# A change to a kernel

A Trainium2 kernel in raw Bass. Each change is traced through the code before it is run; then its result is given, and at the end why.

## The inputs

From the reference program:

~~~python
kernel_name = 'mk_seq_preln_d1_jaxref_r8_412ad1'
_drawn_inputs = setup_inputs
def setup_inputs(seed: int=0):
    np.random.seed(seed)
    _w = jnp.asarray
    def _L0_attn_setup():
        import jax, jax.numpy as jnp
        import numpy as np
        HIDDEN = 256
        N_HEADS = 16
        HEAD_DIM = HIDDEN // N_HEADS
        def rotate_half(x):
            x1, x2 = jnp.split(x, 2, axis=-1)
            return jnp.concatenate([-x2, x1], axis=-1)
        key = jax.random.key(seed)
        k0, k1, k2, k3, k4 = jax.random.split(key, 5)
        B, S = (1, 256)
        scale = 1.0 / np.sqrt(HIDDEN)
        return {'hidden_states': jax.random.normal(k0, (B, S, HIDDEN), dtype=jnp.float32), 'Wq': jax.random.normal(k1, (HIDDEN, HIDDEN), dtype=jnp.float32) * scale, 'Wk': jax.random.normal(k2, (HIDDEN, HIDDEN), dtype=jnp.float32) * scale, 'Wv': jax.random.normal(k3, (HIDDEN, HIDDEN), dtype=jnp.float32) * scale, 'Wo': jax.random.normal(k4, (HIDDEN, HIDDEN), dtype=jnp.float32) * scale, 'gate': jnp.zeros((1, N_HEADS, 1, 1), dtype=jnp.float32)}
    _L0_attn_in = _L0_attn_setup()
    def _L0_ffn_setup():
        import jax, jax.numpy as jnp
        import numpy as np
        B, S, H, F, E, K = (2, 128, 256, 688, 8, 2)
        key = jax.random.key(seed)
        k0, k1, k2, k3, k4 = jax.random.split(key, 5)
        x = jax.random.normal(k0, (B, S, H), dtype=jnp.float32)
        router_w = jax.random.normal(k1, (E, H), dtype=jnp.float32) * 0.02
        gate_w = jax.random.normal(k2, (E, F, H), dtype=jnp.float32) * 0.02
        up_w = jax.random.normal(k3, (E, F, H), dtype=jnp.float32) * 0.02
        down_w = jax.random.normal(k4, (E, H, F), dtype=jnp.float32) * 0.02
        return {'x': x, 'router_w': router_w, 'gate_w': gate_w, 'up_w': up_w, 'down_w': down_w}
    _L0_ffn_in = _L0_ffn_setup()
    _d = {'L0_attn_hidden_states': _L0_attn_in['hidden_states'], 'L0_attn_Wq': _L0_attn_in['Wq'], 'L0_attn_Wk': _L0_attn_in['Wk'], 'L0_attn_Wv': _L0_attn_in['Wv'], 'L0_attn_Wo': _L0_attn_in['Wo'], 'L0_attn_gate': _L0_attn_in['gate'], 'L0_ffn_router_w': _L0_ffn_in['router_w'], 'L0_ffn_gate_w': _L0_ffn_in['gate_w'], 'L0_ffn_up_w': _L0_ffn_in['up_w'], 'L0_ffn_down_w': _L0_ffn_in['down_w']}
    _x0 = _d['L0_attn_hidden_states']
    _d['L0_attn_hidden_states'] = jax.random.normal(jax.random.fold_in(jax.random.key(seed), 1), (1, 1024, 256), dtype=_x0.dtype)
    del _x0
    return _d
def setup_inputs(seed=0):
    import zlib
    import numpy as np
    out = dict(_drawn_inputs(seed))
    spreads = {'L0_attn_gate': (0.0, 0.8)}
    factors = {'L0_ffn_router_w': 3.276,
     'L0_ffn_gate_w': 2.879,
     'L0_ffn_up_w': 2.855,
     'L0_ffn_down_w': 2.86}
    for name, (base, spread) in spreads.items():
        noise = np.random.default_rng([zlib.crc32(name.encode()), seed]).standard_normal(out[name].shape)
        drawn = base * np.exp(spread * noise) if base else spread * noise
        out[name] = jnp.asarray(drawn.astype(out[name].dtype))
    for name, factor in factors.items():
        out[name] = (out[name] * factor).astype(out[name].dtype)
    return out
~~~

## The kernel

This version passes the check below. Parts that the changes do not touch are left out, as marked.

~~~python
from contextlib import ExitStack
import concourse.bass as bass
from concourse import mybir
from concourse.alu_op_type import AluOpType as ALU
import numpy as np
ACT = mybir.ActivationFunctionType
F32, BF16, U32, I32 = mybir.dt.float32, mybir.dt.bfloat16, mybir.dt.uint32, mybir.dt.int32
AX = mybir.AxisListType
P = 128
T, H, NH = 1024, 256, 16
HD = H // NH
TT, HB = T // P, H // P
HALF = T // 2
E, F, K = 8, 688, 2
FB = [P, P, P, P, 88, 88]
FO = [sum(FB[:i]) for i in range(len(FB))]
FN = F // 2
NTILE = (K * T + E * (P - 1)) // P
EARLY = 2
PAIRS = (EARLY + NTILE - 1) // 2
NSLOT = (E * T) + P
ROW = H + 2
EPS = 1e-5
NQ = NH // 4
UNITS = 2 * NQ
STEPS = 32
GROUPS = 6
QPART = [0, 0, 1, 1, 0, 2]
KPART = [0, 1, 0, 1, 2, 0]
SROWS = GROUPS * HD
LEAD = 44
PEEL = 11
C_ID, C_MASK, C_TRI, C_LTI, C_J, C_IOTA = 0, 128, 256, 384, 448, 512
C_EVEN = C_IOTA + E
C_ROW0 = C_EVEN + PAIRS
C_PAD = C_ROW0 + NTILE + 1
C_TOK = C_PAD + 1
C_LIST = C_TOK + TT
C_TAU = C_LIST + E
NCONST = C_TAU + (NTILE + 1) * E
def constants():
    c = np.zeros((P, NCONST), np.float32)
    p = np.arange(P)
    c[:, C_ID:C_ID + P] = np.eye(P)
    c[:, C_MASK:C_MASK + P] = p[:, None] // HD == p[None] // HD
    c[:, C_TRI:C_TRI + P] = p[:, None] < p[None]
    e = np.arange(E)
    c[:, C_LTI:C_LTI + E * E] = (e[None] <= e[:, None]).reshape(-1)
    c[:, C_J:C_J + E * E] = np.tile(np.arange(T // P) * P, E)
    c[:, C_IOTA:C_IOTA + E] = e
    c[:, C_EVEN:C_EVEN + PAIRS] = 2 * np.arange(1, PAIRS + 1) + 1 - EARLY
    c[:, C_ROW0:C_ROW0 + NTILE + 1] = np.arange(NTILE + 1)
    c[:, C_PAD] = T + p
    c[:, C_TOK:C_TOK + TT] = np.arange(TT) * P + p[:, None]
    c[:, C_LIST:C_LIST + E] = e * T
    c[:, C_TAU:] = np.repeat(np.arange(NTILE + 1), E)
    inv_freq = np.float32(1) / np.float32(10000) ** (np.arange(0, H, 2, dtype=np.float32) / np.float32(H))
    angle = inv_freq[:, None] * np.arange(T, dtype=np.float32)[None]
    return c, np.stack([np.cos(angle), np.sin(angle)], 1).astype(np.float32)
def block_kernel(nc, x_d, w_d, rope_d, const_d, gate_d, router_d, gu_d, dn_d, out_d):
    ctx = ExitStack()
    with ctx:
        WORDS = 53200
        mem = ctx.enter_context(nc.sbuf_tensor("mem", [P, WORDS], F32))
        psum = ctx.enter_context(nc.psum_tensor("psum", [P, 8, 512], F32))
        def words(at, *shape, dt=F32, parts=P):
            n = int(np.prod(shape))
            v = mem[0:parts, at:at + (n if dt != BF16 else n // 2)]
            if dt != F32:
                v = v.bitcast(dt)
            names = "abcd"[:len(shape)]
            if len(shape) > 1:
                v = v.rearrange(f"p ({' '.join(names)}) -> p {' '.join(names)}",
                                **dict(zip(names, shape)))
            return v
        G = 0
        gu = words(G, E, HB, 2 * F)
        xn = words(G, TT, H)
        kfeat_tok = words(G, TT, H)
        xnT = words(G + 2048, HB, T)
        qfeat = words(G + 2048, HB, T)
        rope = words(G + 4096, 2, T)
        relu = words(G + 4096, HB, T)
        wqkv = words(G + 6144, 3, HB, H)
        kT = words(G + 7680, HB, T)
        qT = words(G + 9728, HB, T)
        parts = words(G + 11776, 2, 3, HB, T, dt=BF16)
        tmp = words(G + 17920, 4, HALF)
        kfeat = words(G + 19968, HB, T)
        late = G + (E - 1) * HB * 2 * F
        osb = words(late, 2, HALF)
        combT = words(late + 1024, HB, HALF)
        xn2T = words(late + 1024, HB, HALF)
        A = E * HB * 2 * F
        dn = words(A, len(FB), E, H)
        kst = words(A, NQ, 4, T, dt=BF16)
        qst = words(A + 8192, 4, 4, HALF, dt=BF16)
        prob = words(A + 12288, 8, HALF)
        resid = words(A + 12288, 2, HB, HALF)
        tmp_odd = words(A + 14336, 4, HALF)
        at = [A + 16384]
        def keep(*shape, dt=F32, parts=P):
            n = int(np.prod(shape))
            n = n if dt != BF16 else (n + 1) // 2
            v = words(at[0], *shape, dt=dt, parts=parts)
            at[0] += n
            return v
        x = keep(TT, H)
        b_v = at[0]
        v = keep(TT, HB, P + 8)
        vst = keep(2, TT, 4, 32)
        lin = keep(TT, H)
        b_end = at[0]
        comb = keep(4, H)
        wo = keep(HB, H)
        const = keep(NCONST)
        xn2 = keep(4, K, ROW)
        ident_b = keep(P, dt=BF16)
        state = keep(HB, P + 8)
        stat = keep(TT, 6)
        mv = keep(TT, 2)
        rstd = keep(TT)
        gate = keep(NH)
        gate_e = keep(NH)
        gate_1 = keep(NH)
        omg = keep(NH)
        half_c = keep(TT)
        gate_2 = keep(2, NH)
        lin_r = keep(3, 8)
        lin_g = keep(3, 8)
        den_r = keep(4, 4)
        den_g = keep(4, 4)
        mx = keep(2, 16)
        mhl = keep(2, 16, dt=BF16)
        mT = keep(P, dt=BF16, parts=32)
        router = keep(HB, E)
        lg = keep(4, E)
        top = keep(4, 8)
        topi = keep(4, 8, dt=U32)
        topf = keep(4, K)
        onehot = keep(K, 4, E)
        chosen = keep(TT, E, dt=BF16)
        tri_b = keep(P, dt=BF16)
        ones_b = keep(P, dt=BF16)
        pw_d = keep(4)
        pw_e = keep(4)
        pw_s = keep(4)
        cnt = keep(E)
        cmp = keep(E, E)
        tiles = keep(E)
        cum = keep(E)
        pos = keep(4, E)
        sel = keep(K, 4, E)
        slot_f = keep(K, 4)
        slot = keep(2, K, 4, dt=U32)
        tau = keep(NTILE + 1, E)
        tau_n = keep(NTILE + 1, E)
        ex_f = keep(NTILE + 1)
        ex_n = keep(NTILE + 1)
        ex_r = keep(NTILE + 1)
        ex_i = keep(EARLY + NTILE + 1, dt=I32)
        row_i = keep(EARLY + NTILE + 1, dt=I32)
        full = keep(E)
        cum_0 = keep(E)
        take = keep(E + 1)
        left_tiles = keep(E)
        delta = keep(E)
        tau_0 = keep(EARLY, E)
        ex_0 = keep(EARLY)
        even = keep(PAIRS)
# ... lines 171 to 176 left out
        at[0] = b_v
# ... lines 178 to 185 left out
        parts_d = nc.dram_tensor("parts_d", [2, 3, H, T], BF16).ap()
        xg_d = nc.dram_tensor("xg_d", [NSLOT, ROW], F32).ap()
        sum_d = nc.dram_tensor("sum_d", [T + P, H], F32).ap()
        def sem(name):
            return ctx.enter_context(nc.semaphore(name))
        x_in = [sem(f"x_in{i}") for i in range(4)]
        w_in = [sem(f"w_in{i}") for i in range(3)]
        rope_in, ident_in, const_in, gate_in, wo_in, router_in = (sem(n) for n in
            ("rope_in", "ident_in", "const_in", "gate_in", "wo_in", "router_in"))
        ones_set, kst_set, xg_set, xg_filled = (sem(n) for n in ("ones_set", "kst_set", "xg_set", "xg_filled"))
        identb_ready = sem("identb_ready")
        dve_step = sem("dve_step")
        var_ready, rstd_ready, xn_ready, xnT_ps, xnT_ready = (sem(n) for n in
            ("var_ready", "rstd_ready", "xn_ready", "xnT_ps", "xnT_ready"))
        qk_ps, rope_mul, rope_ready = sem("qk_ps"), sem("rope_mul"), sem("rope_ready")
        hi_ready, res_ready, mid_ready, lo_ready = (sem(n) for n in ("hi_ready", "res_ready", "mid_ready", "lo_ready"))
# ... lines 202 to 227 left out
        QK_IDX = [(0, 0), (0, 1), (1, 0), (1, 1)]
# ... lines 229 to 232 left out
        ALL = STEPS * UNITS
        def attention(eng, steps):
            for t in range(PEEL):
                steps(0, t)
            with eng.Fori(0, NQ // 2) as i:
                for t in range(PEEL, 2 * STEPS + PEEL):
                    steps(i, t)
            for t in range(PEEL, NQ * STEPS):
                steps(NQ // 2, t)
        LW = P + 8
        LIN = [list(range(g, min(g + 3, HB * TT))) for g in range(0, HB * TT, 3)]
        LIN_BANK = [4, 5, 6, 7, 6, 7]
        LIN_STEP = [29, 31, 33, 39, 41, 43]
        def bank(hf, idx):
            return (4, 0, 5, 4, 6, 4, 5, 6)[idx] if hf else 7
        LAST = STEPS * (UNITS - 1)
        def score_bank(n, t):
            return n % 4 if isinstance(n, int) and n >= LAST else 4 + t % 2
        POST = {NQ * STEPS + n: w for n, w in {
# ... lines 252 to 258 left out
        def place(i, t):
            return 2 * i + t // STEPS, t % STEPS, 2 * STEPS * i + t
        block = ctx.enter_context(nc.Block())
        @block.sync
        def _(sp):
# ... lines 264 to 271 left out
            def parts_out(i):
                w, hf = QK_IDX[i]
                for s, ready in enumerate((hi_ready, mid_ready, lo_ready)):
                    sp.wait_ge(ready, i + 1)
                    sp.dma_start(pv[w, s][:, :, cols(hf)], parts[:, w, s, :, cols(hf)]).then_inc(part_out[i][s], 16)
            def k_stack(qd, done):
                for g in range(GROUPS):
                    src = parts_d[0, KPART[g]].rearrange("(q j r) t -> q r j t", j=4, r=HD)[qd]
                    sp.dma_start(kst[g * HD:(g + 1) * HD, qd], src).then_inc(done, 16)
            def q_stack(qd, hf, sl, groups=range(GROUPS)):
                for g in groups:
                    src = parts_d[1, QPART[g]].rearrange("(q j r) t -> q r j t", j=4, r=HD)[qd]
                    sp.dma_start(qst[g * HD:(g + 1) * HD, sl], src[:, :, cols(hf)]).then_inc(q_in, 16)
            def max_rows(u, sl):
                sp.wait_ge(mT_ready, u + 1)
                for s in range(2):
                    dst = qst[SROWS + s:SROWS + s + 1, sl].rearrange("p j q -> p (j q)")
                    sp.dma_start(dst, mT[16 * s:16 * s + 16]).then_inc(mrow_in, 16)
            parts_out(0)
            parts_out(1)
            for i in range(2):
                for s in range(3):
                    sp.wait_ge(part_out[i][s], 16)
            k_stack(0, k0_in)
            parts_out(2)
            for s in range(3):
                sp.wait_ge(part_out[2][s], 16)
                q_stack(0, 0, 0, [g for g in range(GROUPS) if QPART[g] == s])
            for qd in range(1, NQ):
                k_stack(qd, k_in)
                sp.wait_ge(k_in, 16 * GROUPS * qd)
                sp.wait_ge(q_in, 16 * GROUPS * qd)
                q_stack(qd, 0, qd)
            parts_out(3)
            for s in range(3):
                sp.wait_ge(part_out[3][s], 16)
            max_rows(0, 0)
            max_rows(1, 1)
            with sp.Fori(1, NQ + 1) as u:
                sp.wait_ge(exp_ready, STEPS * u)
                sp.wait_ge(q_in, 16 * GROUPS * (u + 3))
                q_stack(u - 1, 1, (u + 3) % 4)
                max_rows(u + 1, (u + 1) % 4)
            for u in (UNITS - 2, UNITS - 1):
                max_rows(u, u % 4)
            def start_sum(hf):
                sp.wait_ge(x2_ready, 2 * hf + 2)
                sp.dma_start(sum_d[hf * HALF:(hf + 1) * HALF].rearrange("(n p) h -> p n h", p=P),
                             x[:, 4 * hf:4 * hf + 4]).then_inc(sum_init, 16)
            def load_xg(t, par):
                row = sp.value_load(row_i[0:1, bass.ts(t, 1)], min_val=0, max_val=E * T)
                sp.dma_start(xg[:, par], xg_d[bass.ds(row, P), :]).then_inc(xg_in[par], 16)
            start_sum(0)
            sp.dma_start(sum_d[T:], x[:, 0]).then_inc(sum_init, 16)
            sp.wait_ge(v_staged, UNITS)
            sp.wait_ge(early_ready, 2)
            sp.wait_ge(scattered[0], 16 * K * 4)
            for t in range(EARLY):
                load_xg(t, t)
            start_sum(1)
            sp.wait_ge(scattered[1], 16 * K * 4)
            sp.wait_ge(expert_ready, 2)
            pairs = sp.value_load(pairs_i[0:1, 0:1], min_val=1, max_val=PAIRS)
            left = sp.value_load(pairs_i[0:1, 1:2], min_val=0, max_val=1)
            with sp.Fori(0, PAIRS) as i:
                with sp.If_lt(sp.to_reg(i), pairs):
                    for r in (1, 2):
                        t = 2 * i + r
                        sp.wait_ge(xgT_ready, t)
                        load_xg(t + 1, (r + 1) % 2)
            sp.wait_ge(y_added, 32 * pairs + 16 * left + 16)
            sp.dma_start(out_d.rearrange("o (p n) h -> p (o n h)", p=P),
                         sum_d[0:T].rearrange("(p n) h -> p (n h)", p=P)).then_inc(out_done, 16)
            sp.wait_ge(out_done, 16)
        @block.gpsimd
        def _(pool):
            pool.memset(half_c, -0.5).then_inc(ones_set, 1)
            pool.memset(v[:, :, :, P:].rearrange("p n b c -> p (n b) c"), 1.0).then_inc(ones_set, 1)
            pool.memset(vst.rearrange("p a n j c -> p (a n j c)"), 1.0).then_inc(ones_set, 1)
            pool.wait_ge(ones_set, 3)
            def reciprocal_root(c, n):
                pool.wait_ge(var_ready, n)
                nc.gpsimd.tensor_tensor(rstd[:, c], rstd[:, c], half_c[:, c], ALU.pow).then_inc(rstd_ready, 1)
            for g in range(4):
                reciprocal_root(slice(2 * g, 2 * g + 2), g + 1)
            two = float(np.array(0xBF80BF80, np.uint32).view(np.float32))
            pool.wait_ge(rstd_ready, 4)
            pool.memset(mem[SROWS:SROWS + 2, A:A + 2 * NQ * T], two).then_inc(kst_set, 1)
            pool.wait_ge(kst_set, 1)
            for i, (w, hf) in enumerate(QK_IDX):
                o, c = (kT, qT)[w], cols(hf)
                pool.wait_ge(rope_mul, i + 1)
                m = (tmp, tmp_odd)[i % 2]
                nc.gpsimd.tensor_tensor(o[:, 0, c], m[:, 0], m[:, 1], ALU.subtract)
                nc.gpsimd.tensor_tensor(o[:, 1, c], m[:, 2], m[:, 3], ALU.add).then_inc(rope_ready, 1)
            tv = tmp.rearrange("p (b h) c -> p b (h c)", b=HB)
            for i, dst in enumerate((kfeat, qfeat)):
                pool.wait_ge(relu_ready, i + 1)
                pool.wait_ge(nexp_ready, i + 1)
                if i == 1:
                    pool.wait_ge(v_ps, 4)
                nc.gpsimd.tensor_tensor(dst, relu, tv, ALU.add).then_inc(feat_ready, 1)
            def stage_v(u, sl, qd):
                c = qd % 2 * 4 * HD
                src = v[:, :, qd // 2, c:c + 4 * HD].rearrange("p n (j c) -> p n j c", c=HD)
                nc.gpsimd.tensor_copy(vst[:, sl, :, :, 0:HD], src).then_inc(v_staged, 1)
            pool.wait_ge(v_ready, 4)
            stage_v(0, 0, 0)
            stage_v(1, 1, 1)
            pool.wait_ge(xg_set, 1)
            pool.wait_ge(lin_ps, len(LIN))
            for i in range(4):
                for s in range(3):
                    pool.wait_ge(part_out[i][s], 16)
            def fill(lo, hi):
                pool.dma_start(xg_d[lo:hi].rearrange("(n p) h -> p n h", p=P),
                               xn2[:, 0, 0:1].to_broadcast([P, (hi - lo) // P, ROW])).then_inc(xg_filled, 16)
            for e in range(E):
                for m in range(2):
                    pool.wait_ge(av_ps, 4 * (e - e % 2) + 2 * (e % 2) + m + 1)
                    if m == 0:
                        fill(e * T, (e + 1) * T)
                    elif e < E - 1:
                        pool.dma_start(gu[:, e], gu_d[:, e]).then_inc(gu_in, 16)
                    else:
                        fill(E * T, NSLOT)
                if e in (2, 4, 6):
                    u = e // 2 + 1
                    stage_v(u, u % 2, u % NQ)
            pool.wait_ge(av_ps, 8 * NQ)
            stage_v(NQ + 1, (NQ + 1) % 2, 1)
            def scatter(hf):
                pool.wait_ge(slot_ready, hf + 1)
                for n in range(4):
                    for k in range(K):
                        pool.indirect_dma_start(
                            out=xg_d, out_offset=bass.IndirectOffsetOnAxis(ap=slot[:, hf, k, n:n + 1], axis=0),
                            in_=xn2[:, n, k], in_offset=None).then_inc(scattered[hf], 16)
            reciprocal_root(slice(0, 4), 5)
            for u in (UNITS - 2, UNITS - 1):
                pool.wait_ge(av_ps, 8 * (u - 1))
                stage_v(u, u % 2, u % NQ)
            pool.wait_ge(xg_filled, 16 * (E + 1))
            scatter(0)
            pool.wait_ge(sct_ps, ALL)
            for c, (o, n) in enumerate(zip(FO, FB)):
                pool.dma_start(dn[0:n, c], dn_d[o:o + n]).then_inc(dn_in, 16)
            reciprocal_root(slice(4, 8), 6)
            pool.wait_ge(lg_ps, 2)
            pool.dma_start(gu[:, E - 1], gu_d[:, E - 1]).then_inc(gu_in, 16)
            scatter(1)
            pool.wait_ge(sum_init, 48)
            def add_y(t, par):
                pool.wait_ge(y_added, 16 * t)
                pool.wait_ge(y_ready, t + 1)
                pool.sem_inc(y_taken, 1)
                pool.indirect_dma_start(
                    out=sum_d, out_offset=bass.IndirectOffsetOnAxis(ap=meta_y[:, par, 1:2], axis=0),
                    in_=yt[:, par], in_offset=None, compute_op=ALU.add).then_inc(y_added, 16)
            pool.wait_ge(expert_ready, 2)
            pairs = pool.value_load(pairs_i[0:1, 0:1], min_val=1, max_val=PAIRS)
# ... lines 433 to 478 left out
            def turned_copy(hf, n):
                if n < 2:
                    act.wait_ge(combT_ps, 2 * hf + n + 1)
                    nc.scalar.copy(combT[:, n], psum[:, bank(hf, n)]).then_inc(combT_ready, 1)
                else:
                    act.wait_ge(xn2T_ps, 2 * hf + n - 1)
                    nc.scalar.copy(xn2T[:, n - 2], psum[:, bank(hf, n + 2)]).then_inc(xn2T_ready, 1)
            def second_exp(hf):
                act.wait_ge(top_ready, hf + 1)
                nc.scalar.activation(pw_e, pw_d, ACT.Exp).then_inc(pexp_ready, 1)
            def osb_copy(u, par):
                act.wait_ge(av_ps, 8 * u + 8)
                nc.scalar.copy(osb[:, par], psum[:, 6]).then_inc(osb_ready, 1)
            def steps(i, t):
                u, r, n = place(i, t)
                if t % 4 == 0 and t >= 8:
                    act.wait_ge(av_ps, 16 * i + t // 4 - 1)
                act.wait_ge(sct_ps, n + 1)
                nc.scalar.activation(prob[:, t % 8], psum[:, score_bank(n, t)], ACT.Exp,
                                     scale=HD ** -0.5).then_inc(exp_ready, 1)
                if r == 3 and t > 3:
                    osb_copy(u - 1, (t // STEPS - 1) % 2)
                if isinstance(n, int) and n in POST:
                    hf, f, k = POST[n]
                    if f == "copy":
                        turned_copy(hf, k)
                    if f == "top":
                        second_exp(0)
            attention(act, steps)
            osb_copy(UNITS - 1, 1)
            turned_copy(1, 1)
            turned_copy(1, 2)
            turned_copy(1, 3)
            second_exp(1)
            def silu(t, par):
                act.wait_ge(gu_ps, t + 1)
                nc.scalar.activation(act_g[:, par].rearrange("p (b c) -> p b c", b=2),
                                     psum[:, 0:2, 0:FN], ACT.Silu).then_inc(silu_ready, 1)
            def weigh(t, par):
                act.wait_ge(y_ps, t + 1)
                nc.scalar.activation(yt[:, par], psum[:, 6, 0:H], ACT.Copy,
                                     scale=meta_y[:, par, 0:1].bitcast(F32)).then_inc(y_ready, 1)
            silu(0, 0)
            act.wait_ge(expert_ready, 2)
            pairs = act.value_load(pairs_i[0:1, 0:1], min_val=1, max_val=PAIRS)
            left = act.value_load(pairs_i[0:1, 1:2], min_val=0, max_val=1)
            with act.Fori(0, PAIRS) as i:
                with act.If_lt(act.to_reg(i), pairs):
                    for r in (1, 2):
                        t = 2 * i + r
                        silu(t, r % 2)
                        act.wait_ge(y_added, 32 * i)
                        weigh(t - 1, (r + 1) % 2)
            with act.If(left):
                silu(2 * pairs + 1, 1)
            act.wait_ge(y_added, 32 * pairs)
            weigh(2 * pairs, 0)
            with act.If(left):
                weigh(2 * pairs + 1, 1)
        @block.vector
        def _(dve):
            V = nc.vector
            chain = [0]
            def link(ins):
                chain[0] += 1
                ins.then_inc(dve_step, 1)
                dve.wait_ge(dve_step, chain[0])
            def spreads(lo, hi):
                for n in range(lo, hi):
                    ins = V.bn_aggr(mv[:, n], stat[:, n])
                link(ins)
                V.tensor_scalar(rstd[:, lo:hi], mv[:, lo:hi, 1], EPS, None, ALU.add).then_inc(var_ready, 1)
            def normalise(i):
                dve.wait_ge(rstd_ready, i + 1)
                for n in (2 * i, 2 * i + 1):
                    V.tensor_scalar(xn[:, n], x[:, n], mv[:, n, 0:1], rstd[:, n:n + 1],
                                    ALU.subtract, ALU.mult).then_inc(xn_ready, 1)
            for i in range(4):
                dve.wait_ge(x_in[i], 16)
                for n in (2 * i, 2 * i + 1):
                    ins = V.bn_stats(stat[:, n], x[:, n])
                link(ins)
                spreads(2 * i, 2 * i + 2)
                if i:
                    normalise(i - 1)
            normalise(3)
            dve.wait_ge(ident_in, 16)
            dve.wait_ge(const_in, 16)
            V.tensor_copy(ident_b, ident).then_inc(identb_ready, 1)
            V.tensor_copy(tri_b, const[:, C_TRI:C_TRI + P])
            V.memset(ones_b, 1.0)
            V.memset(xn2[:, 0, 0, 0:H + 1], 0.0)
            V.tensor_copy(xn2[:, 0, 0, H + 1:ROW].bitcast(U32), const[:, C_PAD:C_PAD + 1]).then_inc(xg_set, 1)
            dve.wait_ge(gexp_ready, 1)
            link(V.tensor_scalar(gate_1, gate_e, 1.0, None, ALU.add))
            link(V.reciprocal(gate, gate_1))
            for k in range(2):
                V.tensor_copy(gate_2[:, k], gate)
            link(V.tensor_tensor(omg, gate, gate_e, ALU.mult))
            dve.wait_ge(rope_in, 16)
            def split(i):
                w, hf = QK_IDX[i]
                dve.wait_ge(hi_ready, i + 1)
                V.tensor_tensor(resid[:, i % 2], (kT, qT)[w][:, :, cols(hf)], parts[:, w, 0, :, cols(hf)],
                                ALU.subtract).then_inc(res_ready, 1)
                dve.wait_ge(mid_ready, i + 1)
                V.tensor_tensor(parts[:, w, 2, :, cols(hf)], resid[:, i % 2], parts[:, w, 1, :, cols(hf)],
                                ALU.subtract).then_inc(lo_ready, 1)
            for i, (w, hf) in enumerate(QK_IDX):
                c, b = cols(hf), 4 + 2 * (i % 2)
                dve.wait_ge(qk_ps, i + 1)
                if i >= 2:
                    dve.wait_ge(rope_ready, i - 1)
                m = (tmp, tmp_odd)[i % 2]
                V.tensor_tensor(m[:, 0], psum[:, b], rope[:, 0, c], ALU.mult)
                V.tensor_tensor(m[:, 1], psum[:, b + 1], rope[:, 1, c], ALU.mult)
                V.tensor_tensor(m[:, 2], psum[:, b + 1], rope[:, 0, c], ALU.mult)
                V.tensor_tensor(m[:, 3], psum[:, b], rope[:, 1, c], ALU.mult).then_inc(rope_mul, 1)
                if i:
                    split(i - 1)
            split(3)
            def score_side(i, t):
                u, s, _ = place(i, t)
                par, k, pair = t // STEPS % 2, s // 2, STEPS * i + t // 2
                if s % 2:
                    dve.wait_ge(sc_ps, pair + 1)
                    V.tensor_reduce(mx[:, par, k:k + 1], banks(2 * (k % 2), 2), AX.X, ALU.max).then_inc(max_ready, 1)
                if s == STEPS - 1:
                    dve.wait_ge(max_ready, pair + 1)
                    V.tensor_copy(mhl[:, 0], mx[:, par]).then_inc(mhl_ready, 1)
                    dve.wait_ge(mhl_ready, 2 * u + 1)
                    V.tensor_tensor(mhl[:, 1], mx[:, par], mhl[:, 0], ALU.subtract).then_inc(mhl_ready, 1)
                if s == 5 and t > 5:
                    max_turned(u - 1)
            def max_turned(u):
                dve.wait_ge(mT_ps, u + 1)
                dve.wait_ge(mrow_in, 32 * u)
                V.tensor_copy(mT, psum[0:32, 7, 0:P // 2].bitcast(BF16)).then_inc(mT_ready, 1)
            tv = tmp.rearrange("p (b h) c -> p b (h c)", b=HB)
            def minimum(i):
                dve.wait_ge(rope_ready, 4)
                if i == 1:
                    dve.wait_ge(feat_ready, 1)
                V.tensor_scalar(tv, (kT, qT)[i], 0.0, None, ALU.min).then_inc(neg_ready, 1)
            def mask_state():
                dve.wait_ge(st_ps, 4)
                src = psum[:, 4, 0:HB * LW].rearrange("p (b c) -> p b c", b=HB)
                mask = const[:, C_MASK:C_MASK + P]
                V.tensor_tensor(state[:, :, 0:P], src[:, :, 0:P], mask.unsqueeze(1).to_broadcast([P, HB, P]), ALU.mult)
                V.tensor_tensor(state[:, :, P:], src[:, :, P:], mask[:, 0:P:HD].unsqueeze(1).to_broadcast([P, HB, 8]),
                                ALU.mult).then_inc(st_ready, 1)
            def lin_scale(j):
                g0, m = LIN[j][0], len(LIN[j])
                dve.wait_ge(lin_ps, j + 1)
                src = psum[:, LIN_BANK[j], 0:m * LW].rearrange("p (g c) -> p g c", g=m)
                link(V.reciprocal(lin_r[:, 0:m], src[:, :, P:]))
                g = gate_2.rearrange("p a (b h) -> p (a b) h", h=8)[:, g0 % HB:g0 % HB + m]
                link(V.tensor_tensor(lin_g[:, 0:m], lin_r[:, 0:m], g, ALU.mult))
                V.tensor_tensor(lin.rearrange("p n (b h c) -> p (n b) h c", b=HB, c=HD)[:, g0:g0 + m],
                                src[:, :, 0:P].rearrange("p g (h c) -> p g h c", c=HD),
                                lin_g[:, 0:m].unsqueeze(3).to_broadcast([P, m, 8, HD]), ALU.mult).then_inc(lin_ready, 1)
# ... lines 640 to 663 left out
            def add_x(hf, n):
                dve.wait_ge(wo_ps, 2 * hf + n + 1)
                c = slice(4 * hf + 2 * n, 4 * hf + 2 * n + 2)
                V.tensor_tensor(x[:, c], x[:, c], psum[:, bank(hf, 2 + n)].rearrange("p (n c) -> p n c", n=2),
                                ALU.add).then_inc(x2_ready, 1)
                dve.wait_ge(x2_ready, 2 * hf + n + 1)
                for m in range(c.start, c.stop):
                    ins = V.bn_stats(stat[:, m], x[:, m])
                if n == 1:
                    link(ins)
            def second_norm(hf):
                dve.wait_ge(rstd_ready, 5 + hf)
                if hf:
                    dve.wait_ge(scattered[0], 16 * K * 4)
                else:
                    dve.wait_ge(xg_filled, 16 * (E + 1))
                for k in range(K):
                    for n in range(4):
                        m = 4 * hf + n
                        V.tensor_scalar(xn2[:, n, k, 0:H], x[:, m], mv[:, m, 0:1], rstd[:, m:m + 1],
                                        ALU.subtract, ALU.mult).then_inc(xn2_ready, 1)
# ... lines 685 to 716 left out
            def early_tiles():
                but_last = const[:, C_LTI + (E - 2) * E:C_LTI + (E - 1) * E]
                link(V.tensor_copy(cnt, psum[:, 7, 4 * E:5 * E]))
                link(V.scalar_tensor_tensor(out=full, in0=cnt, scalar=float(P), in1=but_last,
                                            op0=ALU.is_ge, op1=ALU.mult))
                link(V.tensor_tensor(cmp, full.unsqueeze(1).to_broadcast([P, E, E]),
                                     const[:, C_LTI:C_LTI + E * E].rearrange("p (e j) -> p e j", e=E), ALU.mult))
                link(V.tensor_reduce(cum_0, cmp, AX.X, ALU.add))
                V.memset(take[:, E:], 0.0)
                V.scalar_tensor_tensor(out=take[:, 0:E], in0=cum_0, scalar=float(EARLY), in1=full,
                                       op0=ALU.is_le, op1=ALU.mult)
                link(V.tensor_tensor(tau_0, cum_0.unsqueeze(1).to_broadcast([P, EARLY, E]),
                                     const[:, C_TAU:C_TAU + EARLY * E].rearrange("p (n e) -> p n e", e=E), ALU.is_le))
                link(V.tensor_reduce(ex_0, tau_0, AX.X, ALU.add))
                V.tensor_scalar(ex_i[:, 0:EARLY], ex_0, float(E - 2), None, ALU.min).then_inc(early_ready, 1)
                V.tensor_scalar(row_i[:, 0:EARLY], ex_0, float(T), None, ALU.mult).then_inc(early_ready, 1)
            def steps(i, t):
                u, r, n = place(i, t)
# ... lines 735 to 754 left out
            def xgT_copy(t, par):
                dve.wait_ge(xgT_ps, t + 1)
                V.tensor_copy(meta[:, par], xg[:, par, H:ROW].bitcast(U32))
                V.tensor_copy(xgT[:, par], psum[:, 7, 0:HB * P].rearrange("p (b c) -> p b c", b=HB)).then_inc(xgT_ready, 1)
# ... lines 759 to 773 left out
            link(V.tensor_reduce(tiles, cmp, AX.X, ALU.add))
            V.scalar_tensor_tensor(out=delta, in0=take[:, 1:E + 1], scalar=float(TT), in1=tiles,
                                   op0=ALU.add, op1=ALU.subtract)
            link(V.tensor_tensor(left_tiles, tiles, take[:, 0:E], ALU.subtract))
# ... lines 778 to 784 left out
            link(V.scalar_tensor_tensor(out=left_f, in0=pairs_f, scalar=-2.0, in1=cum[:, E - 1:E],
                                        op0=ALU.mult, op1=ALU.add))
            V.tensor_scalar(pairs_i[:, 1:2], left_f, float(EARLY - 1), None, ALU.add)
            link(V.tensor_tensor(tau, cum.unsqueeze(1).to_broadcast([P, NTILE + 1, E]),
                                 const[:, C_TAU:].rearrange("p (n e) -> p n e", e=E), ALU.is_le))
            V.tensor_reduce(ex_f, tau, AX.X, ALU.add)
            link(V.tensor_tensor(tau_n, tau, delta.unsqueeze(1).to_broadcast([P, NTILE + 1, E]), ALU.mult))
            link(V.tensor_reduce(ex_n, tau_n, AX.X, ALU.add))
            V.tensor_scalar(ex_i[:, EARLY:], ex_f, float(E - 1), None, ALU.min).then_inc(expert_ready, 1)
            link(V.scalar_tensor_tensor(out=ex_r, in0=ex_n, scalar=take[:, 0:1], in1=const[:, C_ROW0:C_ROW0 + NTILE + 1],
                                        op0=ALU.add, op1=ALU.add))
            V.tensor_scalar(row_i[:, EARLY:], ex_r, float(P), float(E * T), ALU.mult, ALU.min).then_inc(expert_ready, 1)
            def hidden(t, par):
                dve.wait_ge(silu_ready, t + 1)
                V.tensor_tensor(hid[:, par].rearrange("p (b c) -> p b c", b=2),
                                act_g[:, par].rearrange("p (b c) -> p b c", b=2),
                                psum[:, 2:4, 0:FN], ALU.mult).then_inc(hid_ready, 1)
            def hidT_copy(t, par):
                dve.wait_ge(hidT_ps, t + 1)
                V.tensor_copy(hidT[:, par, 0:4], psum[:, 4].rearrange("p (c t) -> p c t", c=4))
                V.tensor_copy(hidT[0:FB[4], par, 4:6], psum[0:FB[4], 5, 0:2 * P].rearrange("p (c t) -> p c t", c=2)
                              ).then_inc(hidT_ready, 1)
# ... lines 807 to 811 left out
            def take_meta(t, par):
                dve.wait_ge(y_added, 16 * (t - 1))
                dve.wait_ge(xgT_ready, t + 1)
                V.tensor_copy(meta_y[:, par], meta[:, par])
# ... lines 816 to 828 left out
        def _(pe):
            def mm(*a, **k):
                return nc.tensor.matmul(*a, **k)
# ... lines 832 to 857 left out
            def lin_turn(b, g):
                pe.wait_ge(feat_ready, 1)
                pe.wait_ge(rope_mul, 4)
                for n in range(4):
                    ins = nc.tensor.transpose(psum[:, 4 + 2 * b + g, n * P:(n + 1) * P],
                                              kfeat[:, b, (4 * g + n) * P:(4 * g + n + 1) * P], ident)
                ins.then_inc(kft_ps, 1)
            def lin_state(b, g):
                pe.wait_ge(kft_ready, 2 * b + g + 1)
                pe.wait_ge(ones_set, 2)
                for n in range(4 * g, 4 * g + 4):
                    ins = mm(psum[:, 4, b * LW:(b + 1) * LW], kfeat_tok[:, n, b * P:(b + 1) * P], v[:, n, b],
                             start=(n == 0), stop=(n == TT - 1))
                ins.then_inc(st_ps, 1)
# ... lines 872 to 884 left out
            def score(i, t):
# ... lines 886 to 891 left out
                if kh == 0 and t >= 4:
                    pe.wait_ge(max_ready, pair - 1)
                ins = mm(psum[:, 2 * (k % 2) + kh], qst[0:SROWS, u % 4, j, qb * P:(qb + 1) * P],
                         kst[0:SROWS, u % NQ, j, cols(kh)], start=True, stop=True)
                if kh:
                    ins.then_inc(sc_ps, 1)
            def turn_max(u, first=False):
                pe.wait_ge(mhl_ready, 2 * u + 2)
                nc.tensor.transpose(psum[0:32, 7, 0:P // 2].bitcast(BF16),
                                    mhl.rearrange("p s k -> p (s k)"), ident_b).then_inc(mT_ps, 1)
            def score_t(i, t):
# ... lines 903 to 910 left out
                elif t >= 2:
                    pe.wait_ge(exp_ready, n - 1)
                mm(psum[:, score_bank(n, t)], kst[0:SROWS + 2, u % NQ, j, kb * P:(kb + 1) * P],
                   qst[0:SROWS + 2, u % 4, j], start=True, stop=True).then_inc(sct_ps, 1)
            def product(i, g):
                u, kb = 2 * i + g // 8, g % 8
                pe.wait_ge(exp_ready, 2 * STEPS * i + 4 * g + 4)
                if kb == 0:
                    if g:
                        pe.wait_ge(osb_ready, u)
                    pe.wait_ge(v_staged, u + 1)
                for j in range(4):
                    ins = mm(psum[32 * j:32 * j + 32, 6], vst[:, g // 8 % 2, kb, j], prob[:, (4 * g + j) % 8],
                             start=(kb == 0), stop=(kb == 7), skip_group_check=True)
                ins.then_inc(av_ps, 1)
            def turn_o(u, par):
                pe.wait_ge(osb_ready, u + 1)
                pe.wait_ge(mT_ready, u + 2 if not isinstance(u, int) else min(u + 2, UNITS))
                if isinstance(u, int) and u == NQ:
                    pe.wait_ge(x2_ready, 2)
                if isinstance(u, int) and u == NQ + 1:
                    pe.wait_ge(slot_ready, 1)
                for b in range(4):
                    ins = nc.tensor.transpose(psum[:, 7, b * P:(b + 1) * P], osb[:, par, b * P:(b + 1) * P], ident)
                ins.then_inc(oT_ps, 1)
            def project(hf, k, blocks):
                for n in range(2):
                    for b in blocks:
                        ins = mm(psum[:, bank(hf, 2 + k), n * H:(n + 1) * H],
                                 combT[:, b, (2 * k + n) * P:(2 * k + n + 1) * P], wo[:, b],
                                 start=(n == b == 0), stop=(b == HB - 1), skip_group_check=True)
                return ins
            def post(hf, f, k):
                if f == "combT":
                    if hf:
                        pe.wait_ge(oT_read, 4 * (NQ + 2 * k + 2))
                        pe.wait_ge(exp_ready, LAST)
                    else:
                        pe.wait_ge(oT_read, 4 * NQ)
                        if k:
                            pe.wait_ge(combT_ready, 1)
                    for n in range(4):
                        ins = nc.tensor.transpose(psum[:, bank(hf, k), n * P:(n + 1) * P],
                                                  comb[:, n, k * P:(k + 1) * P], ident)
                    ins.then_inc(combT_ps, 1)
                if f == "wo":
                    blocks = range(HB) if not hf else (0,)
                    pe.wait_ge(combT_ready, 2 * hf + len(blocks))
                    pe.wait_ge(wo_in, 16)
                    if k and not hf:
                        pe.wait_ge(mT_ready, NQ + 2)
                    ins = project(hf, k, blocks)
                    if not hf:
                        ins.then_inc(wo_ps, 1)
                if f == "xn2T":
                    b = k - 2
                    pe.wait_ge(xn2_ready, 8 * hf + 4)
                    if not hf:
                        pe.wait_ge(xn2T_ready, 1) if b else pe.wait_ge(oT_read, 4 * (NQ + 1))
                    for n in range(4):
                        ins = nc.tensor.transpose(psum[:, bank(hf, 4 + b), n * P:(n + 1) * P],
                                                  xn2[:, n, 0, b * P:(b + 1) * P], ident)
                    ins.then_inc(xn2T_ps, 1)
                if f == "logits":
                    pe.wait_ge(xn2T_ready, 2 * hf + 2)
                    pe.wait_ge(router_in, 16)
                    for n in range(4):
                        for b in range(HB):
                            ins = mm(psum[:, bank(hf, 6), n * E:(n + 1) * E], xn2T[:, b, n * P:(n + 1) * P],
                                     router[:, b], start=(b == 0), stop=(b == HB - 1))
                    ins.then_inc(lg_ps, 1)
                if f == "rank":
                    if not hf:
                        pe.wait_ge(mT_ready, NQ + 3)
                    pe.wait_ge(chosen_ready, hf + 1)
                    o = psum[:, bank(hf, 7), 0:4 * E]
                    c = chosen[:, 4 * hf:4 * hf + 4].rearrange("p n e -> p (n e)")
                    mm(o, tri_b, c, start=True, stop=False)
                    for n in range(4 * hf + 3):
                        m = max(n - 4 * hf + 1, 0)
                        ins = mm(o[:, m * E:].rearrange("p (n e) -> p n e", e=E), ones_b,
                                 chosen[:, n:n + 1].to_broadcast([P, 4 - m, E]), start=False,
                                 stop=(n == 4 * hf + 2))
                    o = psum[:, 4, 0:E] if hf else psum[:, 7, 4 * E:5 * E]
                    for n in range(4 * hf + 4):
                        ins = mm(o, ones_b, chosen[:, n], start=(n == 0), stop=(n == 4 * hf + 3))
                    ins.then_inc(rank_ps, 1)
            pe.wait_ge(kst_set, 1)
            pe.wait_ge(identb_ready, 1)
            pe.wait_ge(v_ready, 4)
            pe.wait_ge(k0_in, 16 * GROUPS)
            for s in range(LEAD):
                score(0, s)
                if s in (11, 13, 15, 17):
                    lin_turn((s - 11) // 4, (s - 11) // 2 % 2)
                if s in (19, 21, 23, 25):
                    lin_state((s - 19) // 4, (s - 19) // 2 % 2)
                if s == 35:
                    pe.wait_ge(kft_ready, 4)
                    turn_max(0)
                if s in LIN_STEP:
                    lin_out(LIN_STEP.index(s))
            pe.wait_ge(lin_ready, 2)
            pe.wait_ge(ones_set, 3)
            def steps(i, t):
                u, r, n = place(i, t)
                score_t(i, t)
                if not (isinstance(n, int) and n + LEAD >= ALL):
                    score(i, t + LEAD)
                if t == 4:
                    pe.wait_ge(lin_ready, 5)
                if t % 4 == 1 and t > 1:
                    product(i, t // 4 - 1)
                if r == 8 and t > 8:
                    turn_o(u - 1, (t // STEPS - 1) % 2)
                if (t + LEAD) % STEPS == 3:
                    m = 2 * i + (t + LEAD) // STEPS - 1
                    if not (isinstance(n, int) and n + LEAD > ALL + 3):
                        pe.wait_ge(oT_read, 4 * (m - 1))
                        pe.wait_ge(lin_ready, 6)
                        if isinstance(m, int) and m == NQ + 1:
                            pe.wait_ge(x2_ready, 1)
                        if isinstance(m, int) and m == NQ + 2:
                            pe.wait_ge(lg_read, 1)
                        turn_max(m)
                if isinstance(n, int) and n in POST:
                    post(*POST[n])
            def load_expert(t):
                return pe.value_load(ex_i[0:1, bass.ts(t, 1)], min_val=0, max_val=E - 1)
            def columns(par, e, chunks):
                for c in chunks:
                    for b in range(HB):
                        ins = mm(psum[:, c, 0:FN], xgT[:, par, b], gu[:, e, b, c * FN:(c + 1) * FN],
                                 start=(b == 0), stop=(b == HB - 1))
                return ins
            def gate_up(t, par, e):
                pe.wait_ge(xgT_ready, t + 1)
                pe.wait_ge(hid_ready, t)
                columns(par, e, range(4)).then_inc(gu_ps, 1)
            def turn_x(par, loads):
                pe.wait_ge(xg_in[par], 16 * loads)
                for b in range(HB):
                    ins = nc.tensor.transpose(psum[:, 7, b * P:(b + 1) * P], xg[:, par, b * P:(b + 1) * P], ident)
                ins.then_inc(xgT_ps, 1)
            attention(pe, steps)
            product(NQ // 2, NQ * STEPS // 4 - 1)
            pe.wait_ge(oT_read, 4 * (UNITS - 1))
            turn_o(UNITS - 1, 1)
            post(1, "combT", 1)
            turn_x(0, 1)
            pe.wait_ge(combT_ready, 4)
            for k in range(2):
                project(1, k, (1,)).then_inc(wo_ps, 1)
            pe.wait_ge(xgT_ready, 1)
            turn_x(1, 1)
            pe.wait_ge(early_ready, 2)
            pe.wait_ge(gu_in, 16 * (E - 1))
            e0 = load_expert(0)
            columns(0, e0, (0, 1))
            post(1, "xn2T", 2)
            post(1, "xn2T", 3)
# ... lines 1072 to 1075 left out
            def turn_hidden(t, par):
                pe.wait_ge(hid_ready, t + 1)
                for c, (o, n) in enumerate(zip(FO, FB)):
                    ins = nc.tensor.transpose(psum[0:n, 4 + c // 4, (c % 4) * P:(c % 4 + 1) * P],
                                              hid[:, par, o:o + n], ident)
                ins.then_inc(hidT_ps, 1)
            def down(t, par, e):
                pe.wait_ge(hidT_ready, t + 1)
                pe.wait_ge(y_ready, t)
                for c, n in enumerate(FB):
                    ins = mm(psum[:, 6, 0:H], hidT[0:n, par, c], dn[0:n, c, e], start=(c == 0),
                             stop=(c == len(FB) - 1))
                ins.then_inc(y_ps, 1)
# ... lines 1089 to 1113 left out
def kernel(**inputs):
    from concourse import bacc
    from concourse.bass_utils import run_bass_kernel_spmd
    f = {n.removeprefix("L0_"): np.asarray(a) for n, a in inputs.items()}
    rows = lambda w: w.T.reshape(HB, P, -1).transpose(1, 0, 2)
    weights = np.stack([rows(f[n]) for n in ("attn_Wk", "attn_Wq", "attn_Wv", "attn_Wo")], 1)
    gate_up = np.concatenate([f["ffn_gate_w"], f["ffn_up_w"]], 1)
    const, rope = constants()
    arrays = {
# ... lines 1123 to 1130 left out
    }
    arrays = {n: np.ascontiguousarray(a) for n, a in arrays.items()}
    nc = bacc.Bacc("TRN2", target_bir_lowering=False, num_devices=1)
    args = [nc.dram_tensor(n, a.shape, mybir.dt.from_np(a.dtype), kind="ExternalInput").ap()
            for n, a in arrays.items()]
    args.append(nc.dram_tensor("out", [1, T, H], F32, kind="ExternalOutput").ap())
# ... lines 1137 to 1139 left out
~~~

## The check

Each version is built for the chip and then run in the instruction-level simulator with its race detector on. The run must end, and the outputs must be finite and agree with the reference within bounds. A version can fail by a data race, a semaphore race, a deadlock, NaN or inf, wrong values, a read of memory that it has not written, or a refusal by the build. The simulator fills memory that was never written with NaN and refuses most reads of bytes that still belong to an earlier tile.

## Change 1, to the kernel above

~~~diff
--- before.py
+++ after.py
@@ -30,6 +30,7 @@
 SROWS = GROUPS * HD
 LEAD = 44
 PEEL = 11
+MINUS_ONES = float(np.array(0xBF80BF80, np.uint32).view(np.float32))
 C_ID, C_MASK, C_TRI, C_LTI, C_J, C_IOTA = 0, 128, 256, 384, 448, 512
 C_EVEN = C_IOTA + E
 C_ROW0 = C_EVEN + PAIRS
@@ -95,6 +96,7 @@
         dn = words(A, len(FB), E, H)
         kst = words(A, NQ, 4, T, dt=BF16)
         qst = words(A + 8192, 4, 4, HALF, dt=BF16)
+        max_ones = mem[SROWS:SROWS + 2, A:A + 2 * NQ * T]
         prob = words(A + 12288, 8, HALF)
         resid = words(A + 12288, 2, HB, HALF)
         tmp_odd = words(A + 14336, 4, HALF)
@@ -349,15 +351,13 @@
             pool.memset(v[:, :, :, P:].rearrange("p n b c -> p (n b) c"), 1.0).then_inc(ones_set, 1)
             pool.memset(vst.rearrange("p a n j c -> p (a n j c)"), 1.0).then_inc(ones_set, 1)
             pool.wait_ge(ones_set, 3)
+            pool.memset(max_ones[:, NQ * T:], MINUS_ONES).then_inc(ones_set, 1)
+            pool.wait_ge(ones_set, 4)
             def reciprocal_root(c, n):
                 pool.wait_ge(var_ready, n)
                 nc.gpsimd.tensor_tensor(rstd[:, c], rstd[:, c], half_c[:, c], ALU.pow).then_inc(rstd_ready, 1)
             for g in range(4):
                 reciprocal_root(slice(2 * g, 2 * g + 2), g + 1)
-            two = float(np.array(0xBF80BF80, np.uint32).view(np.float32))
-            pool.wait_ge(rstd_ready, 4)
-            pool.memset(mem[SROWS:SROWS + 2, A:A + 2 * NQ * T], two).then_inc(kst_set, 1)
-            pool.wait_ge(kst_set, 1)
             for i, (w, hf) in enumerate(QK_IDX):
                 o, c = (kT, qT)[w], cols(hf)
                 pool.wait_ge(rope_mul, i + 1)
@@ -553,6 +553,7 @@
                 for n in (2 * i, 2 * i + 1):
                     V.tensor_scalar(xn[:, n], x[:, n], mv[:, n, 0:1], rstd[:, n:n + 1],
                                     ALU.subtract, ALU.mult).then_inc(xn_ready, 1)
+            V.memset(max_ones[:, 0:NQ * T], MINUS_ONES).then_inc(kst_set, 1)
             for i in range(4):
                 dve.wait_ge(x_in[i], 16)
                 for n in (2 * i, 2 * i + 1):
@@ -996,6 +997,7 @@
                         ins = mm(o, ones_b, chosen[:, n], start=(n == 0), stop=(n == 4 * hf + 3))
                     ins.then_inc(rank_ps, 1)
             pe.wait_ge(kst_set, 1)
+            pe.wait_ge(ones_set, 4)
             pe.wait_ge(identb_ready, 1)
             pe.wait_ge(v_ready, 4)
             pe.wait_ge(k0_in, 16 * GROUPS)
~~~

### Trace

1. The hunks in order:
   - A module constant `MINUS_ONES` replaces the local `two`.
   - A view `max_ones` is made over partitions 96 to 97, words A to A+8192.
   - Pool gains a memset of `max_ones[:, NQ * T:]` with a fourth increment of `ones_set` and a wait for 4. It loses the memset of the whole range and the waits `rstd_ready` 4 and `kst_set` 1.
   - Vector gains a memset of `max_ones[:, 0:NQ * T]` that increments `kst_set`.
   - PE gains `pe.wait_ge(ones_set, 4)`.

2. Do the two memsets cover what one did? NQ * T = 4 * 1024 = 4096 words. Vector writes words A to A+4096 and Pool writes A+4096 to A+8192. `kst` holds 4*4*1024 bf16, which is 8192 words from A. One `qd` takes 4*1024 bf16 = 2048 words, so Vector fills qd 0 and 1 and Pool fills qd 2 and 3. The halves touch without overlap and leave no hole before `qst` at A+8192.

3. Is the value the same? 0xBF80BF80 viewed as float32 is a finite number, kept exactly in a Python float and written back as fp32. Each half word is bf16 -1.0, as before. `np` is imported before the constant, and the printed uses of `two` are gone. Both engines may write SBUF, the view is F32 with a 4-byte-aligned start, and partition 96 begins a quadrant. Neither memset has an input, so the Trainium skill's hang condition for a Vector instruction with two SBUF inputs in different quadrants cannot name it.

4. Both memsets now start near the beginning. Could another early tenant hold rows 96 to 97 of these words? A = 8*2*1376 = 22016. `kfeat` starts at 19968 and has 2048 words, so it ends at 22016 exactly. `tmp` ends at 19968. `resid` starts at A+12288, `tmp_odd` at A+14336, and `x` at A+16384. Only `kst` and `dn` share the words.

5. Do the `k_stack` DMAs meet the memsets? They write `kst[g * HD:(g + 1) * HD, qd]` for g = 0 to 5, partitions 0 to 95. The first is 0 to 15 and the last is 80 to 95. `max_rows` does write rows 96 and 97, but in `qst`, from A+8192. Neither DMA shares a byte with a memset.

6. Who reads the rows first? `score` takes `kst[0:SROWS, ...]`, 96 partitions. `score_t` takes `kst[0:SROWS + 2, ...]`, and PE runs it only inside `attention(pe, steps)`. Some lines of `score_t` are left out, but the waits precede the whole loop. `pe.wait_ge(kst_set, 1)` stands for Vector's half, and its only printed increment is on that memset. `pe.wait_ge(ones_set, 4)` stands for Pool's half. At u % NQ = 0 or 1 the first wait matters, at 2 or 3 the second. Both increments ride on the writing instruction.

7. Can `ones_set` reach 4 too early or confuse an older wait? Pool issues three increments, waits for 3, then issues the fourth. A value of 4 therefore requires all four memsets. PE waits for 4 first, and its later waits for 2 in `lin_state` and 3 before `steps` are already true. Pool's wait for 3 cannot be met by the fourth increment, which comes after it.

8. What did the removed waits guard? `rstd_ready` 4 was followed by Pool's memset, which reads no `rstd`. Vector's `normalise(i)` still waits for `rstd_ready` i + 1. The next Pool work is `pool.wait_ge(rope_mul, i + 1)` and writes of `kT` or `qT` from `tmp` or `tmp_odd`, inputs that Vector completed. The second use of `rstd[:, 0:4]` waits for `var_ready` 5. Vector reaches its fifth increment only after `normalise` saw all four `rstd_ready` increments, so the old Pool writes are finished.

9. The later overwrite is `pool.dma_start(dn[0:n, c], ...)`, which covers 128 partitions, rows 96 and 97 included. Pool no longer observes `kst_set` itself, and Vector's memset is now foreign to it. The DMA follows `pool.wait_ge(sct_ps, ALL)`. Those PE increments come after both PE waits of step 6, so Vector's memset, Pool's memset and the last `kst` reads all precede the DMA.

10. Can any wait hang? Vector's memset waits for nothing and leaves `chain` alone, since it increments `kst_set` and not `dve_step`. Pool's fourth memset waits only for Pool's own three. Its neighbours touch `half_c`, `v`, `vst` and `rstd`, and Vector's next instruction reads `x` and writes `stat`, all elsewhere. If the two engines contend for the shared port, one blocks for a while, which costs time only.

11. No fault remains. The riskiest new access is Vector's early write of `kst` rows that Pool's `dn` DMA later overwrites. It is closed by `pool.wait_ge(sct_ps, ALL)` behind `pe.wait_ge(kst_set, 1)`. The Pool half is closed for its readers by `pe.wait_ge(ones_set, 4)`. The forecast is that the version passes.

Verdict before the run: it passes the check (chance of passing: 95 in 100).

### Result

The version passed the check. It also gave the right result on a Trainium2 chip.

## Why change 1 passed

A near version failed with a data race:

~~~text
RaceCondition: Serialization hazard (Pool instruction with Q7 core 6 writing SBUF partitions 96-111 then Pool instruction with Q7 core 0 writing SBUF partitions 96-111): the earlier instruction is Pool instruction #7 and engine Pool is only synchronized with Pool instructions through #4 when the current instruction issues; two Q7 cores both reading, or both writing, the same 16 SBUF partitions at the same time can corrupt data and hang the Pool engine (seen on trn2 hardware). Make the Pool engine wait for the earlier instruction's completion before it issues the current one.
Earlier instruction:
[cut]
~~~

From that version to this one:

~~~diff
--- before.py
+++ after.py
@@ -351,6 +351,7 @@
             pool.memset(v[:, :, :, P:].rearrange("p n b c -> p (n b) c"), 1.0).then_inc(ones_set, 1)
             pool.memset(vst.rearrange("p a n j c -> p (a n j c)"), 1.0).then_inc(ones_set, 1)
-            pool.memset(max_ones[:, NQ * T:], MINUS_ONES).then_inc(kst_set, 1)
             pool.wait_ge(ones_set, 3)
+            pool.memset(max_ones[:, NQ * T:], MINUS_ONES).then_inc(ones_set, 1)
+            pool.wait_ge(ones_set, 4)
             def reciprocal_root(c, n):
                 pool.wait_ge(var_ready, n)
@@ -996,5 +997,6 @@
                         ins = mm(o, ones_b, chosen[:, n], start=(n == 0), stop=(n == 4 * hf + 3))
                     ins.then_inc(rank_ps, 1)
-            pe.wait_ge(kst_set, 2)
+            pe.wait_ge(kst_set, 1)
+            pe.wait_ge(ones_set, 4)
             pe.wait_ge(identb_ready, 1)
             pe.wait_ge(v_ready, 4)
~~~

The place most likely to break is Pool's own order. `max_ones` starts at partition 96, so its memset has core 0 write partitions 96 and 97. The full-height memsets of `half_c`, `v` and `vst` start at 0, so there core 6 serves 96 to 111. Different addresses do not help: the message forbids two cores writing the same 16 partitions at the same time, and program order does not prevent it. The Trainium skill's GPSIMD page likewise says consecutive Pool instructions are no barrier between cores; the rule on shared partitions comes from the message.

The near version issued `pool.memset(max_ones[:, NQ * T:], MINUS_ONES)` above `pool.wait_ge(ones_set, 3)`. The message reports core 6 and then core 0 on 96-111, with Pool synchronized only through #4 while the earlier instruction is #7, likely the `vst` or another full-height memset. Here the wait for 3 comes first.

`pool.wait_ge(ones_set, 4)` then separates the `max_ones` memset from the first `ALU.pow`, whose operands start at 0. `var_ready` comes from Vector and would not order that pair; removing this wait alone was not run. In the kernel before the change, `pool.wait_ge(rstd_ready, 4)` and `pool.wait_ge(kst_set, 1)` stood on the two sides of the memset. For PE, `kst_set` 1 and `ones_set` 4 cover the two halves.

The trace in hindsight. The forecast was right, and steps 2, 6, 7 and 9 properly close coverage, first use, the counts and the `dn` overwrite. The reasons miss the main risk. Step 8 asks what the removed waits guarded and answers only with data dependences, such as that the memset "reads no `rstd`"; it never sees that they kept core 0 and core 6 apart on partitions 96 to 111. Step 10 closes the Pool neighbours because they are "all elsewhere", an address argument that would equally have passed the near version. Step 7 uses Pool's wait for 3 only for its count, and Pool's own wait for 4 is named in step 1 alone, with no reason given. Step 6 notes that lines of `score_t` are left out but rests on waits placed before the loop. The pass, also on the chip, agrees with the closed doubts about coverage and order.

To carry over. When a Pool compute instruction whose operands start at a partition other than 0 is moved, count the Q7 cores from its start partition and check for a Pool wait on completion or an explicit drain between it and each neighbouring Pool instruction in which another core serves the same 16 partitions, both reading or both writing them, even where the addresses differ.
